# A change to a kernel

A Trainium2 kernel in Tile for eight cores. Each change is traced through the code before it is run; then its result is given, and at the end why.

## The inputs

From the reference program:

~~~python
kernel_name = 'mk_audio_tower_d1_tok_aud1d512_r4_9e9fda'
~~~

The reference program's inputs, by name, type and shape, before any split over the cores:

~~~text
x: bfloat16 [64, 5000]
L0_tok_weight: bfloat16 [16, 5000, 128]
L0_tok_bias: bfloat16 [16, 128]
L0_tok_mask: bfloat16 [5000, 128]
L0_ffn_gate_w: bfloat16 [8, 128]
L0_ffn_gate_b: bfloat16 [8]
L0_ffn_sw1: bfloat16 [2, 512, 128]
L0_ffn_sb1: bfloat16 [2, 512]
L0_ffn_sw2: bfloat16 [2, 128, 512]
L0_ffn_sb2: bfloat16 [2, 128]
L0_ffn_rw1: bfloat16 [8, 512, 128]
L0_ffn_rb1: bfloat16 [8, 512]
L0_ffn_rw2: bfloat16 [8, 128, 512]
L0_ffn_rb2: bfloat16 [8, 128]
~~~

## The kernel

This version passes the check below.

~~~python
import ml_dtypes
import numpy as np
import concourse.bass as bass
from concourse import mybir
from concourse.libnrt import PhysicalAddress, get_dma_mask_from_physical, logical_to_physical_core_id
BF = mybir.dt.bfloat16
F32 = mybir.dt.float32
I32 = mybir.dt.int32
U32 = mybir.dt.uint32
ALU = mybir.AluOpType
ACTF = mybir.ActivationFunctionType
GROUPS = [list(range(8))]
NB, NE, NG, ND = 64, 16, 625, 128
PG, JG = 125, 5
PM = 112
BIG = 1e30
def input_shard_spec():
    g = ("core_a", "core_b", "hbm")
    return {
        "x": (None, g),
        "L0_tok_weight": (None, g, None),
        "L0_tok_mask": (g, None),
    }
def _consts():
    a = np.zeros((128, 160), np.float32)
    a[:, :128] = np.eye(128)
    p = np.arange(128)[:, None]
    q = np.arange(32)[None, :]
    a[:, 128:] = np.where((p % 32) // 16 == q // 16, 0.0, BIG)
    b = np.zeros((64, 143), np.float32)
    for r in range(8):
        for i in range(8):
            b[r * 8 + i, 15 + 16 * i] = 1.0
    c = np.zeros((16, 128 + 512 + 128), np.float32)
    for e in range(16):
        c[e, e:128:16] = 1.0
    for k in range(4):
        c[k, 128 + k * 128 : 128 + (k + 1) * 128] = 1.0
    c[:, 640:] = 1.0
    return [m.astype(ml_dtypes.bfloat16) for m in (a, b, c)]
def kernel(tc, ins, outs):
    nc = tc.nc
    out = outs[0]
    x_d, w_d, m_d = ins["x"], ins["L0_tok_weight"], ins["L0_tok_mask"]
    ca_d, cb_d, cc_d = [nc.inline_tensor(m, name=f"kconst{i}") for i, m in enumerate(_consts())]
    with (
        tc.sbuf_pool(name="sb", bufs=1) as sb,
        tc.psum_pool(name="ps", bufs=1) as ps,
    ):
        def st(shape, dt, name):
            return sb.tile(shape, dt, name=name)
        def psA(name):
            return ps.tile([128, 1024], F32, name=name, tag="A", bufs=2)
        def psB(shape, dt, name):
            return ps.tile(shape, dt, name=name, tag="B", bufs=2)
        def psC(shape, dt, name):
            return ps.tile(shape, dt, name=name, tag="C", bufs=2)
        ca = st([128, 160], BF, "ca")
        cb = st([64, 143], BF, "cb")
        cc_ = st([16, 768], BF, "cc_")
        ident = ca[:, 0:128]
        x_s = st([64, NG], BF, "x_s")
        mask = st([PG, JG * 128], BF, "mask")
        wt = [st([PG, 4, JG * 128], BF, f"wt{q}") for q in range(4)]
        wm = [st([PG, 4, JG * 128], BF, f"wm{q}") for q in range(4)]
        part = [st([64, 512], BF, f"part{q}") for q in range(4)]
        got = [st([64, 512], BF, f"got{q}") for q in range(4)]
        fin = st([128, 8, 128], BF, "fin")
        xT = st([PG, JG, 64], BF, "xT")
        w1n = st([128, 10, 512], BF, "w1n")
        w2n = st([128, 10, 512], BF, "w2n")
        w1T = [st([128, 2, 4, 128], BF, f"w1T{i}") for i in range(5)]
        w2T = [st([128, 2, 4, 128], BF, f"w2T{i}") for i in range(5)]
        tokb = st([16, 128], BF, "tokb")
        b1n = st([10, 512], BF, "b1n")
        b1p = st([128, 10, 4], BF, "b1p")
        b1T = st([4, 10, 128], BF, "b1T")
        rb2 = st([1, 1024], BF, "rb2")
        sb2 = st([2, 128], BF, "sb2")
        gb = st([1, 8], BF, "gb")
        gw = st([8, 128], BF, "gw")
        gwT = st([128, 8], BF, "gwT")
        nc.gpsimd.memset(fin[:], 0.0)
        nc.gpsimd.dma_start(out=ca[:], in_=ca_d[:, :])
        nc.gpsimd.dma_start(out=cb[:], in_=cb_d[:, :])
        nc.gpsimd.dma_start(out=cc_[:], in_=cc_d[:, :])
        nc.sync.dma_start(out=x_s[:], in_=x_d[:, :])
        nc.scalar.dma_start(out=mask[0:PM, :], in_=m_d[0 : PM * JG, :].rearrange("(p j) d -> p (j d)", j=JG))
        nc.scalar.dma_start(out=mask[PM:PG, :], in_=m_d[PM * JG : NG, :].rearrange("(p j) d -> p (j d)", j=JG))
        for q in range(4):
            nc.sync.dma_start(
                out=wt[q][0:PM, :, :],
                in_=w_d[4 * q : 4 * q + 4, 0 : PM * JG, :].rearrange("e (p j) d -> p e (j d)", j=JG),
            )
            nc.scalar.dma_start(
                out=wt[q][PM:PG, :, :],
                in_=w_d[4 * q : 4 * q + 4, PM * JG : NG, :].rearrange("e (p j) d -> p e (j d)", j=JG),
            )
        nc.gpsimd.dma_start(out=tokb[:], in_=ins["L0_tok_bias"][:, :])
        nc.gpsimd.dma_start(out=gw[:], in_=ins["L0_ffn_gate_w"][:, :])
        nc.gpsimd.dma_start(out=gb[:], in_=ins["L0_ffn_gate_b"][:].rearrange("(a e) -> a e", a=1))
        nc.gpsimd.dma_start(out=b1n[0:2, :], in_=ins["L0_ffn_sb1"][:, :])
        nc.gpsimd.dma_start(out=b1n[2:10, :], in_=ins["L0_ffn_rb1"][:, :])
        nc.gpsimd.dma_start(out=rb2[:], in_=ins["L0_ffn_rb2"][:, :].rearrange("(a e) d -> a (e d)", a=1))
        nc.gpsimd.dma_start(out=sb2[:], in_=ins["L0_ffn_sb2"][:, :])
        for name, dst in (("w1", w1n), ("w2", w2n)):
            pass
        sw1, rw1, sw2, rw2 = (ins["L0_ffn_" + k] for k in ("sw1", "rw1", "sw2", "rw2"))
        def ld1(i0, i1, src):
            nc.sync.dma_start(
                out=w1n[:, i0:i1, :], in_=src.rearrange("e (p c) d -> p e (c d)", c=4)
            )
        def ld2(i0, i1, src):
            nc.sync.dma_start(out=w2n[:, i0:i1, :], in_=src.rearrange("e d f -> d e f"))
        ld1(0, 2, sw1[0:2, :, :])
        ld2(0, 2, sw2[0:2, :, :])
        for k in range(0, 8, 4):
            ld1(2 + k, 6 + k, rw1[k : k + 4, :, :])
            ld2(2 + k, 6 + k, rw2[k : k + 4, :, :])
        xps = psB([PG, JG, 64], BF, "xps")
        for j in range(JG):
            nc.tensor.transpose(xps[:, j, :], x_s[:, j : NG : JG], ident[0:64, 0:64])
        nc.vector.tensor_copy(xT[:], xps[:])
        h_ps = psB([128, 128], F32, "h_ps")
        nc.tensor.matmul(h_ps[:], cc_[0:16, 0:128], tokb[:], start=True, stop=False)
        with tc.collective(
            replica_groups=GROUPS, shared_outs=[g[:] for g in got] + [fin[:]], sems=5
        ) as cc:
            pp = None
            for q in range(4):
                nc.vector.tensor_tensor(
                    out=wm[q][:],
                    in0=wt[q][:],
                    in1=mask[:].unsqueeze(1).to_broadcast([PG, 4, JG * 128]),
                    op=ALU.mult,
                )
                if q % 2 == 0:
                    pp = psA(f"pp{q}")
                po = pp[0:64, (q % 2) * 512 : (q % 2 + 1) * 512]
                for j in range(JG):
                    nc.tensor.matmul(
                        po, xT[:, j, :], wm[q][:, :, j * 128 : (j + 1) * 128],
                        start=(j == 0), stop=(j == JG - 1),
                    )
                nc.scalar.copy(part[q][:], po)
                inc = cc.remote_dma_broadcast_einops(
                    got[q][:], part[q][:], remote_sem=cc.sems[q],
                    rearrange="R (S b) f -> S (R b) f", sizes=dict(S=8, b=8),
                )
                cc.wait_inc(cc.sems[q], inc, acquire=[got[q][:]])
                for k in range(4):
                    e = 4 * q + k
                    nc.tensor.matmul(
                        h_ps[:], cb[:, 15 - e : 143 - e], got[q][:, k * 128 : (k + 1) * 128],
                        start=False, stop=(e == 15),
                    )
            def stats(src, tag):
                bs = st([128, 6], F32, "bs" + tag)
                mv = st([128, 2], F32, "mv" + tag)
                nc.vector.bn_stats(out=bs[:], in_=src)
                nc.vector.bn_aggr(out=mv[:], in_=bs[:])
                return mv
            def rsqrt(v, n, tag):
                y = st([128, n], F32, "y" + tag)
                u = st([128, n], F32, "u" + tag)
                nc.vector.tensor_scalar(
                    out=y[:].bitcast(I32), in0=v.bitcast(I32), scalar1=-0.5, scalar2=1597463007.0,
                    op0=ALU.mult, op1=ALU.add,
                )
                for _ in range(3):
                    nc.vector.scalar_tensor_tensor(
                        out=u[:], in0=y[:], scalar=-0.5, in1=y[:], op0=ALU.mult, op1=ALU.mult
                    )
                    nc.vector.tensor_tensor(out=u[:], in0=u[:], in1=v, op=ALU.mult)
                    nc.vector.scalar_tensor_tensor(
                        out=y[:], in0=u[:], scalar=1.5, in1=y[:], op0=ALU.add, op1=ALU.mult
                    )
                return y
            mv1 = stats(h_ps[:], "1")
            h = st([128, 128], F32, "h")
            nc.scalar.copy(h[:], h_ps[:])
            v2 = st([128, 2], F32, "v2")
            nc.vector.tensor_scalar(out=v2[:, 0:1], in0=mv1[:, 1:2], scalar1=1e-5, scalar2=None, op0=ALU.add)
            nc.vector.tensor_scalar(out=v2[:, 1:2], in0=mv1[:, 1:2], scalar1=128.0, scalar2=None, op0=ALU.mult)
            y2 = rsqrt(v2[:], 2, "1")
            xl = st([128, 128], BF, "xl")
            nc.vector.tensor_scalar(
                out=xl[:], in0=h_ps[:], scalar1=mv1[:, 0:1], scalar2=y2[:, 0:1],
                op0=ALU.subtract, op1=ALU.mult,
            )
            nrm = st([128, 1], F32, "nrm")
            rn = st([128, 1], F32, "rn")
            nc.vector.tensor_scalar(
                out=nrm[:], in0=v2[:, 1:2], scalar1=y2[:, 1:2], scalar2=y2[:, 0:1],
                op0=ALU.mult, op1=ALU.mult,
            )
            nc.vector.tensor_scalar(out=nrm[:], in0=nrm[:], scalar1=1e-12, scalar2=None, op0=ALU.add)
            nc.vector.reciprocal(out=rn[:], in_=nrm[:])
            xn = st([128, 128], BF, "xn")
            nc.vector.tensor_scalar(out=xn[:], in0=xl[:], scalar1=rn[:], scalar2=None, op0=ALU.mult)
            xnT_ps = psB([128, 128], BF, "xnT_ps")
            nc.tensor.transpose(xnT_ps[:], xn[:], ident)
            xnT = st([128, 128], BF, "xnT")
            nc.vector.tensor_copy(xnT[:], xnT_ps[:])
            s_ps = psB([128, 32], F32, "s_ps")
            for g in range(4):
                sl = slice(32 * g, 32 * g + 32)
                nc.tensor.matmul(
                    s_ps[sl, :], xnT[:, sl], xnT[:, sl], start=True, stop=True, tile_position=(0, 32 * g)
                )
            s2 = st([128, 32], F32, "s2")
            nc.scalar.activation(s2[:], s_ps[:], ACTF.Square)
            ns = st([128, 32], F32, "ns")
            nmx = st([128, 1], F32, "nmx")
            nc.vector.tensor_tensor(out=ns[:], in0=ca[:, 128:160], in1=s2[:], op=ALU.subtract)
            nc.vector.tensor_reduce(out=nmx[:], in_=ns[:], op=ALU.min, axis=mybir.AxisListType.X)
            ew = st([128, 32], BF, "ew")
            rs = st([128, 1], F32, "rs")
            nc.scalar.activation(ew[:], ns[:], ACTF.Exp, bias=nmx[:], scale=-1.0, accum_out=rs[:])
            wT = st([128, 128], BF, "wT")
            nc.gpsimd.memset(wT[:], 0.0)
            for g in range(4):
                sl = slice(32 * g, 32 * g + 32)
                nc.vector.transpose(out=wT[sl, sl], in_=ew[sl, :])
            rr = st([128, 1], F32, "rr")
            nc.vector.reciprocal(out=rr[:], in_=rs[:])
            c_ps = psB([128, 128], F32, "c_ps")
            nc.tensor.matmul(c_ps[:], wT[:], xl[:], start=True, stop=True)
            h2 = st([128, 128], F32, "h2")
            nc.vector.scalar_tensor_tensor(
                out=h2[:], in0=c_ps[:], scalar=rr[:], in1=h[:], op0=ALU.mult, op1=ALU.add
            )
            mv2 = stats(h2[:], "2")
            v3 = st([128, 1], F32, "v3")
            nc.vector.tensor_scalar(out=v3[:], in0=mv2[:, 1:2], scalar1=1e-5, scalar2=None, op0=ALU.add)
            y3 = rsqrt(v3[:], 1, "2")
            t = st([128, 128], BF, "t")
            nc.vector.tensor_scalar(
                out=t[:], in0=h2[:], scalar1=mv2[:, 0:1], scalar2=y3[:], op0=ALU.subtract, op1=ALU.mult
            )
            tT_ps = psB([128, 128], BF, "tT_ps")
            nc.tensor.transpose(tT_ps[:], t[:], ident)
            tT = st([128, 128], BF, "tT")
            nc.vector.tensor_copy(tT[:], tT_ps[:])
            bp_ps = psB([128, 4, 10], BF, "bp_ps")
            for c in range(4):
                nc.tensor.transpose(bp_ps[:, c, :], b1n[:, c:512:4], ident[0:10, 0:10])
            nc.vector.tensor_copy(b1p[:].rearrange("p e c -> p c e"), bp_ps[:])
            for hf in range(2):
                bt_ps = psB([4, 5, 128], BF, "bt_ps")
                for k in range(5):
                    nc.tensor.transpose(bt_ps[:, k, :], b1p[:, hf * 5 + k, :], ident)
                nc.vector.tensor_copy(b1T[:, hf * 5 : hf * 5 + 5, :], bt_ps[:])
            gw_ps = psB([128, 8], BF, "gw_ps")
            nc.tensor.transpose(gw_ps[:], gw[:], ident[0:8, 0:8])
            nc.vector.tensor_copy(gwT[:], gw_ps[:])
            for i in range(5):
                tp = psC([128, 2, 4, 128], BF, "tp1")
                for k in range(2):
                    for c in range(4):
                        nc.tensor.transpose(tp[:, k, c, :], w1n[:, 2 * i + k, c * 128 : (c + 1) * 128], ident)
                nc.scalar.copy(w1T[i][:], tp[:])
                tp = psC([128, 2, 4, 128], BF, "tp2")
                for k in range(2):
                    for c in range(4):
                        nc.tensor.transpose(tp[:, k, c, :], w2n[:, 2 * i + k, c:512:4], ident)
                if i < 3:
                    nc.scalar.copy(w2T[i][:], tp[:])
                else:
                    nc.vector.tensor_copy(w2T[i][:], tp[:])
            ones = cc_[:, 640:768]
            lg_ps = psB([128, 8], F32, "lg_ps")
            nc.tensor.matmul(lg_ps[:], ones[0:1, :], gb[:], start=True, stop=False)
            nc.tensor.matmul(lg_ps[:], tT[:], gwT[:], start=False, stop=True)
            lg = st([128, 8], F32, "lg")
            nc.vector.tensor_copy(lg[:], lg_ps[:])
            top = st([128, 8], F32, "top")
            idx = st([128, 8], U32, "idx")
            nc.vector.max(out=top[:], in_=lg[:])
            nc.vector.max_index(out=idx[:], in_max=top[:], in_values=lg[:])
            idf = st([128, 2], F32, "idf")
            nc.vector.tensor_copy(idf[:], idx[:, 0:2])
            iota = st([128, 8], F32, "iota")
            nc.gpsimd.iota(iota[:], pattern=[[1, 8]], base=0, channel_multiplier=0, allow_small_or_imprecise_dtypes=True)
            hm = st([128, 1], F32, "hm")
            nc.vector.tensor_scalar(out=hm[:], in0=top[:, 0:1], scalar1=-0.5, scalar2=None, op0=ALU.mult)
            th = st([128, 8], F32, "th")
            nc.scalar.activation(th[:], top[:], ACTF.Tanh, bias=hm[:], scale=0.5)
            d1 = st([128, 8], F32, "d1")
            nc.vector.tensor_scalar(out=d1[:], in0=th[:], scalar1=-1.0, scalar2=1.0, op0=ALU.mult, op1=ALU.add)
            nc.vector.reciprocal(out=d1[:], in_=d1[:])
            pe = st([128, 8], F32, "pe")
            nc.vector.tensor_scalar(out=pe[:], in0=d1[:], scalar1=2.0, scalar2=-1.0, op0=ALU.mult, op1=ALU.add)
            se = st([128, 1], F32, "se")
            nc.vector.reduce_sum(out=se[:], in_=pe[:], axis=mybir.AxisListType.X)
            nc.vector.reciprocal(out=se[:], in_=se[:])
            pk = st([128, 2], F32, "pk")
            nc.vector.tensor_scalar(out=pk[:], in0=pe[:, 0:2], scalar1=se[:], scalar2=None, op0=ALU.mult)
            cw0 = st([128, 8], F32, "cw0")
            cw1 = st([128, 8], F32, "cw1")
            cw = st([128, 8], F32, "cw")
            for k, dst in ((0, cw0), (1, cw1)):
                nc.vector.tensor_scalar(
                    out=dst[:], in0=iota[:], scalar1=idf[:, k : k + 1], scalar2=pk[:, k : k + 1],
                    op0=ALU.is_equal, op1=ALU.mult,
                )
            nc.vector.tensor_tensor(out=cw[:], in0=cw0[:], in1=cw1[:], op=ALU.add)
            acc = st([128, 128], F32, "acc")
            res = st([128, 128], BF, "res")
            o_ps = None
            for i in range(5):
                hp = psA(f"hp{i}")
                for k in range(2):
                    e = 2 * i + k
                    nc.tensor.matmul(
                        hp[:, k * 512 : (k + 1) * 512], b1T[:, e, :], cc_[0:4, 128:640], start=True, stop=False
                    )
                    for c in range(4):
                        nc.tensor.matmul(
                            hp[:, k * 512 + c * 128 : k * 512 + (c + 1) * 128], w1T[i][:, k, c, :], tT[:],
                            start=False, stop=(c == 3),
                        )
                hg = sb.tile([128, 2, 4, 128], BF, name="hg", tag="hg", bufs=2)
                nc.scalar.activation(hg[:], hp[:].rearrange("p (k c t) -> p k c t", k=2, c=4), ACTF.Gelu)
                for k in range(2):
                    e = 2 * i + k
                    first = e != 1
                    if first:
                        o_ps = psC([128, 128], F32, "o_ps")
                        if e == 0:
                            nc.tensor.matmul(o_ps[:], ones[0:2, :], sb2[:], start=True, stop=False)
                        else:
                            nc.tensor.matmul(
                                o_ps[:], ones[0:1, :], rb2[:, (e - 2) * 128 : (e - 1) * 128], start=True, stop=False
                            )
                    for c in range(4):
                        nc.tensor.matmul(
                            o_ps[:], hg[:, k, c, :], w2T[i][:, k, c, :], start=False, stop=(c == 3 and e != 0)
                        )
                    if e == 1:
                        nc.vector.tensor_tensor(out=acc[:], in0=o_ps[:], in1=h2[:], op=ALU.add)
                    elif e > 1:
                        dst = res if e == 9 else acc
                        nc.vector.scalar_tensor_tensor(
                            out=dst[:], in0=o_ps[:], scalar=cw[:, e - 2 : e - 1], in1=acc[:],
                            op0=ALU.mult, op1=ALU.add,
                        )
            for arm in tc.SwitchCoreId([mybir.EngineType.Pool], n=256):
                rank = arm.logical % 8
                if rank:
                    node = arm.node_id_4
                    dst = PhysicalAddress.from_phys(
                        logical_to_physical_core_id(arm.logical - rank, node), node_id=node
                    )
                    mask_ = get_dma_mask_from_physical(arm.pa.phys, dst.phys)
                    cc.remote_dma(
                        fin[:, rank, :], res[:], remote_sem=cc.sems[4], pid=dst.pnc,
                        routing_id=dst.rid, dma_engine_mask=mask_,
                    )
                else:
                    node = arm.node_id_4
                    tot = 0
                    for r in range(1, 8):
                        s = logical_to_physical_core_id(arm.logical + r, node)
                        tot += bin(get_dma_mask_from_physical(s, arm.pa.phys)).count("1")
                    cc.wait_inc(cc.sems[4], tot, acquire=[fin[:]])
        outv = out[:, :, :].rearrange("(r b) e d -> (b e) r d", r=8)
        nc.sync.dma_start(out=outv[:, 0, :], in_=res[:])
        nc.scalar.dma_start(out=outv[:, 1:8, :], in_=fin[:, 1:8, :])
~~~

## The check

Each version is built for the chip and then run in the instruction-level simulator with its race detector on. The run must end, and the outputs must be finite and agree with the reference within bounds. A version can fail by a data race, a semaphore race, a deadlock, NaN or inf, wrong values, a read of memory that it has not written, or a refusal by the build. The simulator fills memory that was never written with NaN and refuses most reads of bytes that still belong to an earlier tile. Tile gives a tile its slot at its first write; tiles of one tag take their slots in the order in which the code first writes them, while other ready work may be reordered; a deadlock over slots is found when the kernel is built.

## Change 1, to the kernel above

~~~diff
--- before.py
+++ after.py
@@ -5,38 +5,46 @@
 from concourse.libnrt import PhysicalAddress, get_dma_mask_from_physical, logical_to_physical_core_id
 BF = mybir.dt.bfloat16
 F32 = mybir.dt.float32
-I32 = mybir.dt.int32
 U32 = mybir.dt.uint32
 ALU = mybir.AluOpType
 ACTF = mybir.ActivationFunctionType
+ENG = mybir.EngineType
+AX = mybir.AxisListType
 GROUPS = [list(range(8))]
-NB, NE, NG, ND = 64, 16, 625, 128
+NG = 625
 PG, JG = 125, 5
 PM = 112
 BIG = 1e30
+PIECES = ((0, 4), (4, 4), (8, 4), (12, 2), (14, 2))
 def input_shard_spec():
     g = ("core_a", "core_b", "hbm")
+    q = ("core_b", "hbm")
     return {
         "x": (None, g),
         "L0_tok_weight": (None, g, None),
         "L0_tok_mask": (g, None),
+        "L0_ffn_rw1": ("core_a", q, None),
+        "L0_ffn_rw2": ("core_a", None, q),
+        "L0_ffn_sw1": ("core_a", q, None),
+        "L0_ffn_sw2": ("core_a", None, q),
+        "L0_ffn_rb1": ("core_a", q),
+        "L0_ffn_sb1": ("core_a", q),
     }
 def _consts():
-    a = np.zeros((128, 160), np.float32)
+    a = np.zeros((128, 288), np.float32)
     a[:, :128] = np.eye(128)
     p = np.arange(128)[:, None]
     q = np.arange(32)[None, :]
-    a[:, 128:] = np.where((p % 32) // 16 == q // 16, 0.0, BIG)
-    b = np.zeros((64, 143), np.float32)
+    a[:, 128:160] = np.where((p % 32) // 16 == q // 16, 0.0, BIG)
+    a[:, 160:288] = np.eye(128) - 1.0 / 128
+    b = np.zeros((64, 143 + 8), np.float32)
     for r in range(8):
         for i in range(8):
             b[r * 8 + i, 15 + 16 * i] = 1.0
-    c = np.zeros((16, 128 + 512 + 128), np.float32)
+            b[r * 8 + i, 143 + i] = 1.0
+    c = np.zeros((16, 128), np.float32)
     for e in range(16):
         c[e, e:128:16] = 1.0
-    for k in range(4):
-        c[k, 128 + k * 128 : 128 + (k + 1) * 128] = 1.0
-    c[:, 640:] = 1.0
     return [m.astype(ml_dtypes.bfloat16) for m in (a, b, c)]
 def kernel(tc, ins, outs):
     nc = tc.nc
@@ -46,179 +54,204 @@
     with (
         tc.sbuf_pool(name="sb", bufs=1) as sb,
         tc.psum_pool(name="ps", bufs=1) as ps,
+        tc.manual_schedule(engines={ENG.PE, ENG.Activation, ENG.DVE, ENG.SP, ENG.Pool}),
     ):
         def st(shape, dt, name):
             return sb.tile(shape, dt, name=name)
-        def psA(name):
-            return ps.tile([128, 1024], F32, name=name, tag="A", bufs=2)
+        def psA(shape, dt, name):
+            return ps.tile(shape, dt, name=name, tag="A", bufs=2)
         def psB(shape, dt, name):
-            return ps.tile(shape, dt, name=name, tag="B", bufs=2)
-        def psC(shape, dt, name):
-            return ps.tile(shape, dt, name=name, tag="C", bufs=2)
-        ca = st([128, 160], BF, "ca")
-        cb = st([64, 143], BF, "cb")
-        cc_ = st([16, 768], BF, "cc_")
+            return ps.tile(shape, dt, name=name, tag="B", bufs=4)
+        ca = st([128, 288], BF, "ca")
+        cb = st([64, 151], BF, "cb")
+        cc_ = st([16, 128], BF, "cc_")
         ident = ca[:, 0:128]
+        bigm = ca[:, 128:160]
+        cent = ca[:, 160:288]
         x_s = st([64, NG], BF, "x_s")
         mask = st([PG, JG * 128], BF, "mask")
-        wt = [st([PG, 4, JG * 128], BF, f"wt{q}") for q in range(4)]
-        wm = [st([PG, 4, JG * 128], BF, f"wm{q}") for q in range(4)]
-        part = [st([64, 512], BF, f"part{q}") for q in range(4)]
-        got = [st([64, 512], BF, f"got{q}") for q in range(4)]
+        wt = st([PG, 16, JG * 128], BF, "wt")
+        wm = [st([PG, n, JG * 128], BF, f"wm{i}") for i, (_, n) in enumerate(PIECES)]
+        part = [st([64, n * 128], BF, f"part{i}") for i, (_, n) in enumerate(PIECES)]
+        got = [st([64, n * 128], BF, f"got{i}") for i, (_, n) in enumerate(PIECES)]
         fin = st([128, 8, 128], BF, "fin")
         xT = st([PG, JG, 64], BF, "xT")
-        w1n = st([128, 10, 512], BF, "w1n")
-        w2n = st([128, 10, 512], BF, "w2n")
-        w1T = [st([128, 2, 4, 128], BF, f"w1T{i}") for i in range(5)]
-        w2T = [st([128, 2, 4, 128], BF, f"w2T{i}") for i in range(5)]
+        w1n = st([128, 5, 128], BF, "w1n")
+        w2n = st([128, 5, 128], BF, "w2n")
+        w1c = st([128, 5, 128], BF, "w1c")
+        wsh = st([128, 5, 2, 128], BF, "wsh")
+        wall = [st([128, 8, 2, 128], BF, f"wall{k}") for k in range(5)]
         tokb = st([16, 128], BF, "tokb")
-        b1n = st([10, 512], BF, "b1n")
-        b1p = st([128, 10, 4], BF, "b1p")
-        b1T = st([4, 10, 128], BF, "b1T")
-        rb2 = st([1, 1024], BF, "rb2")
-        sb2 = st([2, 128], BF, "sb2")
-        gb = st([1, 8], BF, "gb")
+        b1n = st([5, 128], BF, "b1n")
+        b2s = st([10, 128], BF, "b2s")
         gw = st([8, 128], BF, "gw")
+        gwc = st([8, 128], BF, "gwc")
+        gb = st([8, 1], BF, "gb")
         gwT = st([128, 8], BF, "gwT")
-        nc.gpsimd.memset(fin[:], 0.0)
-        nc.gpsimd.dma_start(out=ca[:], in_=ca_d[:, :])
-        nc.gpsimd.dma_start(out=cb[:], in_=cb_d[:, :])
-        nc.gpsimd.dma_start(out=cc_[:], in_=cc_d[:, :])
-        nc.sync.dma_start(out=x_s[:], in_=x_d[:, :])
-        nc.scalar.dma_start(out=mask[0:PM, :], in_=m_d[0 : PM * JG, :].rearrange("(p j) d -> p (j d)", j=JG))
-        nc.scalar.dma_start(out=mask[PM:PG, :], in_=m_d[PM * JG : NG, :].rearrange("(p j) d -> p (j d)", j=JG))
-        for q in range(4):
-            nc.sync.dma_start(
-                out=wt[q][0:PM, :, :],
-                in_=w_d[4 * q : 4 * q + 4, 0 : PM * JG, :].rearrange("e (p j) d -> p e (j d)", j=JG),
-            )
+        wT = st([128, 128], BF, "wT")
+        t = st([128, 128], BF, "t")
+        eps = st([128, 1], F32, "eps")
+        iota = st([128, 8], F32, "iota")
+        cwe = st([128, 10], BF, "cwe")
+        nc.vector.memset(fin[:], 0.0)
+        with tc.collective(
+            replica_groups=GROUPS,
+            shared_outs=[g[:] for g in got] + [w[:] for w in wall] + [fin[:]],
+            sems=11,
+        ) as cc:
+            nc.sync.dma_start(out=mask[0:PM, :], in_=m_d[0 : PM * JG, :].rearrange("(p j) d -> p (j d)", j=JG))
+            nc.scalar.dma_start(out=x_s[:], in_=x_d[:, :])
             nc.scalar.dma_start(
-                out=wt[q][PM:PG, :, :],
-                in_=w_d[4 * q : 4 * q + 4, PM * JG : NG, :].rearrange("e (p j) d -> p e (j d)", j=JG),
-            )
-        nc.gpsimd.dma_start(out=tokb[:], in_=ins["L0_tok_bias"][:, :])
-        nc.gpsimd.dma_start(out=gw[:], in_=ins["L0_ffn_gate_w"][:, :])
-        nc.gpsimd.dma_start(out=gb[:], in_=ins["L0_ffn_gate_b"][:].rearrange("(a e) -> a e", a=1))
-        nc.gpsimd.dma_start(out=b1n[0:2, :], in_=ins["L0_ffn_sb1"][:, :])
-        nc.gpsimd.dma_start(out=b1n[2:10, :], in_=ins["L0_ffn_rb1"][:, :])
-        nc.gpsimd.dma_start(out=rb2[:], in_=ins["L0_ffn_rb2"][:, :].rearrange("(a e) d -> a (e d)", a=1))
-        nc.gpsimd.dma_start(out=sb2[:], in_=ins["L0_ffn_sb2"][:, :])
-        for name, dst in (("w1", w1n), ("w2", w2n)):
-            pass
-        sw1, rw1, sw2, rw2 = (ins["L0_ffn_" + k] for k in ("sw1", "rw1", "sw2", "rw2"))
-        def ld1(i0, i1, src):
-            nc.sync.dma_start(
-                out=w1n[:, i0:i1, :], in_=src.rearrange("e (p c) d -> p e (c d)", c=4)
-            )
-        def ld2(i0, i1, src):
-            nc.sync.dma_start(out=w2n[:, i0:i1, :], in_=src.rearrange("e d f -> d e f"))
-        ld1(0, 2, sw1[0:2, :, :])
-        ld2(0, 2, sw2[0:2, :, :])
-        for k in range(0, 8, 4):
-            ld1(2 + k, 6 + k, rw1[k : k + 4, :, :])
-            ld2(2 + k, 6 + k, rw2[k : k + 4, :, :])
-        xps = psB([PG, JG, 64], BF, "xps")
-        for j in range(JG):
-            nc.tensor.transpose(xps[:, j, :], x_s[:, j : NG : JG], ident[0:64, 0:64])
-        nc.vector.tensor_copy(xT[:], xps[:])
-        h_ps = psB([128, 128], F32, "h_ps")
-        nc.tensor.matmul(h_ps[:], cc_[0:16, 0:128], tokb[:], start=True, stop=False)
-        with tc.collective(
-            replica_groups=GROUPS, shared_outs=[g[:] for g in got] + [fin[:]], sems=5
-        ) as cc:
-            pp = None
-            for q in range(4):
+                out=mask[PM:PG, :], in_=m_d[PM * JG : NG, :].rearrange("(p j) d -> p (j d)", j=JG)
+            )
+            nc.scalar.dma_start(
+                out=wt[PM:PG, :, :], in_=w_d[:, PM * JG : NG, :].rearrange("e (p j) d -> p e (j d)", j=JG)
+            )
+            for e0, n in PIECES:
+                nc.sync.dma_start(
+                    out=wt[0:PM, e0 : e0 + n, :],
+                    in_=w_d[e0 : e0 + n, 0 : PM * JG, :].rearrange("e (p j) d -> p e (j d)", j=JG),
+                )
+            nc.sync.dma_start(out=w2n[:, 0:4, :], in_=ins["L0_ffn_rw2"].rearrange("e d f -> d e f"))
+            nc.sync.dma_start(out=w1n[:, 0:4, :], in_=ins["L0_ffn_rw1"].rearrange("e f d -> f e d"))
+            nc.sync.dma_start(out=w2n[:, 4:5, :], in_=ins["L0_ffn_sw2"].rearrange("e d f -> d e f"))
+            nc.sync.dma_start(out=w1n[:, 4:5, :], in_=ins["L0_ffn_sw1"].rearrange("e f d -> f e d"))
+            nc.gpsimd.dma_start(out=ca[:], in_=ca_d[:, :])
+            nc.gpsimd.dma_start(out=cb[:], in_=cb_d[:, :])
+            nc.gpsimd.dma_start(out=cc_[:], in_=cc_d[:, :])
+            nc.gpsimd.dma_start(out=tokb[:], in_=ins["L0_tok_bias"][:, :])
+            nc.gpsimd.dma_start(out=b1n[0:4, :], in_=ins["L0_ffn_rb1"][:, :])
+            nc.gpsimd.dma_start(out=b1n[4:5, :], in_=ins["L0_ffn_sb1"][:, :])
+            nc.gpsimd.dma_start(out=gw[:], in_=ins["L0_ffn_gate_w"][:, :])
+            nc.gpsimd.dma_start(out=gb[:], in_=ins["L0_ffn_gate_b"][:].rearrange("(e a) -> e a", a=1))
+            nc.gpsimd.dma_start(out=b2s[0:8, :], in_=ins["L0_ffn_rb2"][:, :])
+            nc.gpsimd.dma_start(out=b2s[8:10, :], in_=ins["L0_ffn_sb2"][:, :])
+            nc.gpsimd.memset(wT[:], 0.0)
+            nc.gpsimd.memset(t[:, 127:128], 1.0)
+            nc.gpsimd.memset(eps[:], 1e-5)
+            nc.gpsimd.memset(cwe[:, 8:10], 1.0)
+            nc.gpsimd.iota(
+                iota[:], pattern=[[1, 8]], base=0, channel_multiplier=0, allow_small_or_imprecise_dtypes=True
+            )
+            xps = psB([PG, JG, 64], BF, "xps")
+            for j in range(JG):
+                nc.tensor.transpose(xps[:, j, :], x_s[:, j : NG : JG], ident[0:64, 0:64])
+            nc.vector.tensor_copy(xT[:], xps[:])
+            h_ps = psB([128, 128], F32, "h_ps")
+            hT_ps = psB([128, 128], F32, "hT_ps")
+            nc.tensor.matmul(h_ps[:], cc_[:], tokb[:], start=True, stop=False)
+            nc.tensor.matmul(hT_ps[:], tokb[:], cc_[:], start=True, stop=True)
+            incs = {}
+            def gate_prep():
+                nc.vector.tensor_scalar(
+                    out=gwc[:], in0=gw[:], scalar1=gw[:, 127:128], scalar2=None, op0=ALU.subtract
+                )
+                nc.vector.tensor_copy(gwc[:, 127:128], gb[:])
+                gp = psB([128, 16], BF, "gp")
+                nc.tensor.transpose(gp[:, 0:8], gwc[:], ident[0:8, 0:8])
+                nc.tensor.transpose(gp[:, 8:13], b1n[:], ident[0:5, 0:5])
+                nc.vector.tensor_copy(gwT[:], gp[:, 0:8])
+                nc.vector.tensor_copy(w1c[:, :, 127:128], gp[:, 8:13].unsqueeze(2))
+            def produce(i):
+                e0, n = PIECES[i]
                 nc.vector.tensor_tensor(
-                    out=wm[q][:],
-                    in0=wt[q][:],
-                    in1=mask[:].unsqueeze(1).to_broadcast([PG, 4, JG * 128]),
+                    out=wm[i][:],
+                    in0=wt[:, e0 : e0 + n, :],
+                    in1=mask[:].unsqueeze(1).to_broadcast([PG, n, JG * 128]),
                     op=ALU.mult,
                 )
-                if q % 2 == 0:
-                    pp = psA(f"pp{q}")
-                po = pp[0:64, (q % 2) * 512 : (q % 2 + 1) * 512]
+                po = psA([64, n * 128], F32, f"po{i}")
                 for j in range(JG):
                     nc.tensor.matmul(
-                        po, xT[:, j, :], wm[q][:, :, j * 128 : (j + 1) * 128],
+                        po[:], xT[:, j, :], wm[i][:, :, j * 128 : (j + 1) * 128],
                         start=(j == 0), stop=(j == JG - 1),
                     )
-                nc.scalar.copy(part[q][:], po)
-                inc = cc.remote_dma_broadcast_einops(
-                    got[q][:], part[q][:], remote_sem=cc.sems[q],
+                nc.scalar.copy(part[i][:], po[:])
+                incs[i] = cc.remote_dma_broadcast_einops(
+                    got[i][:], part[i][:], remote_sem=cc.sems[i],
                     rearrange="R (S b) f -> S (R b) f", sizes=dict(S=8, b=8),
                 )
-                cc.wait_inc(cc.sems[q], inc, acquire=[got[q][:]])
-                for k in range(4):
-                    e = 4 * q + k
+            def consume(i):
+                e0, n = PIECES[i]
+                cc.wait_inc(cc.sems[i], incs[i], acquire=[got[i][:]])
+                for k in range(n):
+                    e = e0 + k
+                    g = got[i][:, k * 128 : (k + 1) * 128]
                     nc.tensor.matmul(
-                        h_ps[:], cb[:, 15 - e : 143 - e], got[q][:, k * 128 : (k + 1) * 128],
-                        start=False, stop=(e == 15),
-                    )
-            def stats(src, tag):
-                bs = st([128, 6], F32, "bs" + tag)
-                mv = st([128, 2], F32, "mv" + tag)
-                nc.vector.bn_stats(out=bs[:], in_=src)
-                nc.vector.bn_aggr(out=mv[:], in_=bs[:])
-                return mv
-            def rsqrt(v, n, tag):
-                y = st([128, n], F32, "y" + tag)
-                u = st([128, n], F32, "u" + tag)
-                nc.vector.tensor_scalar(
-                    out=y[:].bitcast(I32), in0=v.bitcast(I32), scalar1=-0.5, scalar2=1597463007.0,
-                    op0=ALU.mult, op1=ALU.add,
-                )
-                for _ in range(3):
-                    nc.vector.scalar_tensor_tensor(
-                        out=u[:], in0=y[:], scalar=-0.5, in1=y[:], op0=ALU.mult, op1=ALU.mult
-                    )
-                    nc.vector.tensor_tensor(out=u[:], in0=u[:], in1=v, op=ALU.mult)
-                    nc.vector.scalar_tensor_tensor(
-                        out=y[:], in0=u[:], scalar=1.5, in1=y[:], op0=ALU.add, op1=ALU.mult
-                    )
-                return y
-            mv1 = stats(h_ps[:], "1")
+                        hT_ps[:, e:128:16], g, cb[:, 143:151], start=False, stop=True, skip_group_check=True
+                    )
+                    nc.tensor.matmul(h_ps[:], cb[:, 15 - e : 143 - e], g, start=False, stop=(e == 15))
+            produce(0)
+            gate_prep()
+            produce(1)
+            consume(0)
+            produce(2)
+            consume(1)
+            produce(3)
+            consume(2)
+            produce(4)
+            consume(3)
+            nc.vector.tensor_tensor(
+                out=w1c[:, :, 0:127], in0=w1n[:, :, 0:127],
+                in1=w1n[:, :, 127:128].to_broadcast([128, 5, 127]), op=ALU.subtract,
+            )
+            wp2 = psA([128, 5, 128], BF, "wp2")
+            for k in range(5):
+                nc.tensor.transpose(wp2[:, k, :], w2n[:, k, :], ident)
+            nc.scalar.copy(wsh[:, :, 1, :], wp2[:])
+            wp1 = psA([128, 5, 128], BF, "wp1")
+            for k in range(5):
+                nc.tensor.transpose(wp1[:, k, :], w1c[:, k, :], ident)
+            consume(4)
+            bs1 = st([128, 6], F32, "bs1")
+            mv1 = st([128, 2], F32, "mv1")
+            hT = st([128, 128], BF, "hT")
+            nc.scalar.copy(hT[:], hT_ps[:])
+            nc.vector.bn_stats(out=bs1[:], in_=h_ps[:])
+            nc.vector.bn_aggr(out=mv1[:], in_=bs1[:])
             h = st([128, 128], F32, "h")
             nc.scalar.copy(h[:], h_ps[:])
-            v2 = st([128, 2], F32, "v2")
-            nc.vector.tensor_scalar(out=v2[:, 0:1], in0=mv1[:, 1:2], scalar1=1e-5, scalar2=None, op0=ALU.add)
-            nc.vector.tensor_scalar(out=v2[:, 1:2], in0=mv1[:, 1:2], scalar1=128.0, scalar2=None, op0=ALU.mult)
-            y2 = rsqrt(v2[:], 2, "1")
-            xl = st([128, 128], BF, "xl")
-            nc.vector.tensor_scalar(
-                out=xl[:], in0=h_ps[:], scalar1=mv1[:, 0:1], scalar2=y2[:, 0:1],
-                op0=ALU.subtract, op1=ALU.mult,
-            )
-            nrm = st([128, 1], F32, "nrm")
-            rn = st([128, 1], F32, "rn")
-            nc.vector.tensor_scalar(
-                out=nrm[:], in0=v2[:, 1:2], scalar1=y2[:, 1:2], scalar2=y2[:, 0:1],
-                op0=ALU.mult, op1=ALU.mult,
-            )
-            nc.vector.tensor_scalar(out=nrm[:], in0=nrm[:], scalar1=1e-12, scalar2=None, op0=ALU.add)
-            nc.vector.reciprocal(out=rn[:], in_=nrm[:])
-            xn = st([128, 128], BF, "xn")
-            nc.vector.tensor_scalar(out=xn[:], in0=xl[:], scalar1=rn[:], scalar2=None, op0=ALU.mult)
-            xnT_ps = psB([128, 128], BF, "xnT_ps")
-            nc.tensor.transpose(xnT_ps[:], xn[:], ident)
-            xnT = st([128, 128], BF, "xnT")
-            nc.vector.tensor_copy(xnT[:], xnT_ps[:])
-            s_ps = psB([128, 32], F32, "s_ps")
+            pq = st([128, 2], F32, "pq")
+            nc.scalar.activation(pq[:, 0:1], mv1[:, 1:2], ACTF.Sqrt, bias=eps[:])
+            nc.scalar.activation(pq[:, 1:2], mv1[:, 1:2], ACTF.Sqrt, scale=128.0)
+            nc.vector.tensor_copy(wsh[:, :, 0, :], wp1[:])
+            hC_ps = psB([128, 128], F32, "hC_ps")
+            nc.tensor.matmul(hC_ps[:], cent, hT[:], start=True, stop=True)
+            hC = st([128, 128], BF, "hC")
+            nc.vector.tensor_copy(hC[:], hC_ps[:])
+            for k in range(5):
+                incs[5 + k] = cc.remote_dma_broadcast_einops(
+                    wall[k][:].rearrange("p r a d -> p r (a d)"), wsh[:, k, :, :].rearrange("p a d -> p (a d)"),
+                    remote_sem=cc.sems[5 + k], repeat="R p f -> S p R f",
+                )
+            G = psB([128, 32], F32, "G")
             for g in range(4):
                 sl = slice(32 * g, 32 * g + 32)
-                nc.tensor.matmul(
-                    s_ps[sl, :], xnT[:, sl], xnT[:, sl], start=True, stop=True, tile_position=(0, 32 * g)
-                )
+                nc.tensor.matmul(G[sl, :], hC[:, sl], hC[:, sl], start=True, stop=True, tile_position=(0, 32 * g))
+            nc.vector.scalar_tensor_tensor(
+                out=pq[:, 1:2], in0=pq[:, 0:1], scalar=1e-12, in1=pq[:, 1:2], op0=ALU.mult, op1=ALU.add
+            )
+            rq = st([128, 2], F32, "rq")
+            nc.vector.reciprocal(out=rq[:], in_=pq[:])
+            rrow = st([128, 32], F32, "rrow")
+            nc.vector.transpose(out=rrow[:], in_=rq[:, 1:2].to_broadcast([128, 32]))
+            P = st([128, 32], F32, "P")
+            nc.vector.scalar_tensor_tensor(
+                out=P[:], in0=G[:], scalar=rq[:, 1:2], in1=rrow[:], op0=ALU.mult, op1=ALU.mult
+            )
             s2 = st([128, 32], F32, "s2")
-            nc.scalar.activation(s2[:], s_ps[:], ACTF.Square)
+            nc.vector.tensor_tensor(out=s2[:], in0=P[:], in1=P[:], op=ALU.mult)
             ns = st([128, 32], F32, "ns")
             nmx = st([128, 1], F32, "nmx")
-            nc.vector.tensor_tensor(out=ns[:], in0=ca[:, 128:160], in1=s2[:], op=ALU.subtract)
-            nc.vector.tensor_reduce(out=nmx[:], in_=ns[:], op=ALU.min, axis=mybir.AxisListType.X)
+            nc.vector.tensor_tensor(out=ns[:], in0=bigm, in1=s2[:], op=ALU.subtract)
+            nc.vector.tensor_reduce(out=nmx[:], in_=ns[:], op=ALU.min, axis=AX.X)
             ew = st([128, 32], BF, "ew")
             rs = st([128, 1], F32, "rs")
             nc.scalar.activation(ew[:], ns[:], ACTF.Exp, bias=nmx[:], scale=-1.0, accum_out=rs[:])
-            wT = st([128, 128], BF, "wT")
-            nc.gpsimd.memset(wT[:], 0.0)
+            xl = st([128, 128], BF, "xl")
+            nc.vector.tensor_scalar(
+                out=xl[:], in0=h[:], scalar1=mv1[:, 0:1], scalar2=rq[:, 0:1], op0=ALU.subtract, op1=ALU.mult
+            )
             for g in range(4):
                 sl = slice(32 * g, 32 * g + 32)
                 nc.vector.transpose(out=wT[sl, sl], in_=ew[sl, :])
@@ -230,140 +263,126 @@
             nc.vector.scalar_tensor_tensor(
                 out=h2[:], in0=c_ps[:], scalar=rr[:], in1=h[:], op0=ALU.mult, op1=ALU.add
             )
-            mv2 = stats(h2[:], "2")
-            v3 = st([128, 1], F32, "v3")
-            nc.vector.tensor_scalar(out=v3[:], in0=mv2[:, 1:2], scalar1=1e-5, scalar2=None, op0=ALU.add)
-            y3 = rsqrt(v3[:], 1, "2")
-            t = st([128, 128], BF, "t")
+            bs2 = st([128, 6], F32, "bs2")
+            mv2 = st([128, 2], F32, "mv2")
+            nc.vector.bn_stats(out=bs2[:], in_=h2[:])
+            nc.vector.bn_aggr(out=mv2[:], in_=bs2[:])
+            sd = st([128, 1], F32, "sd")
+            nc.scalar.activation(sd[:], mv2[:, 1:2], ACTF.Sqrt, bias=eps[:])
+            r2 = st([128, 1], F32, "r2")
+            nc.vector.reciprocal(out=r2[:], in_=sd[:])
             nc.vector.tensor_scalar(
-                out=t[:], in0=h2[:], scalar1=mv2[:, 0:1], scalar2=y3[:], op0=ALU.subtract, op1=ALU.mult
+                out=t[:, 0:127], in0=h2[:, 0:127], scalar1=mv2[:, 0:1], scalar2=r2[:],
+                op0=ALU.subtract, op1=ALU.mult,
             )
             tT_ps = psB([128, 128], BF, "tT_ps")
             nc.tensor.transpose(tT_ps[:], t[:], ident)
             tT = st([128, 128], BF, "tT")
             nc.vector.tensor_copy(tT[:], tT_ps[:])
-            bp_ps = psB([128, 4, 10], BF, "bp_ps")
-            for c in range(4):
-                nc.tensor.transpose(bp_ps[:, c, :], b1n[:, c:512:4], ident[0:10, 0:10])
-            nc.vector.tensor_copy(b1p[:].rearrange("p e c -> p c e"), bp_ps[:])
-            for hf in range(2):
-                bt_ps = psB([4, 5, 128], BF, "bt_ps")
-                for k in range(5):
-                    nc.tensor.transpose(bt_ps[:, k, :], b1p[:, hf * 5 + k, :], ident)
-                nc.vector.tensor_copy(b1T[:, hf * 5 : hf * 5 + 5, :], bt_ps[:])
-            gw_ps = psB([128, 8], BF, "gw_ps")
-            nc.tensor.transpose(gw_ps[:], gw[:], ident[0:8, 0:8])
-            nc.vector.tensor_copy(gwT[:], gw_ps[:])
-            for i in range(5):
-                tp = psC([128, 2, 4, 128], BF, "tp1")
-                for k in range(2):
-                    for c in range(4):
-                        nc.tensor.transpose(tp[:, k, c, :], w1n[:, 2 * i + k, c * 128 : (c + 1) * 128], ident)
-                nc.scalar.copy(w1T[i][:], tp[:])
-                tp = psC([128, 2, 4, 128], BF, "tp2")
-                for k in range(2):
-                    for c in range(4):
-                        nc.tensor.transpose(tp[:, k, c, :], w2n[:, 2 * i + k, c:512:4], ident)
-                if i < 3:
-                    nc.scalar.copy(w2T[i][:], tp[:])
-                else:
-                    nc.vector.tensor_copy(w2T[i][:], tp[:])
-            ones = cc_[:, 640:768]
             lg_ps = psB([128, 8], F32, "lg_ps")
-            nc.tensor.matmul(lg_ps[:], ones[0:1, :], gb[:], start=True, stop=False)
-            nc.tensor.matmul(lg_ps[:], tT[:], gwT[:], start=False, stop=True)
-            lg = st([128, 8], F32, "lg")
-            nc.vector.tensor_copy(lg[:], lg_ps[:])
+            nc.tensor.matmul(lg_ps[:], tT[:], gwT[:], start=True, stop=True)
             top = st([128, 8], F32, "top")
             idx = st([128, 8], U32, "idx")
-            nc.vector.max(out=top[:], in_=lg[:])
-            nc.vector.max_index(out=idx[:], in_max=top[:], in_values=lg[:])
             idf = st([128, 2], F32, "idf")
-            nc.vector.tensor_copy(idf[:], idx[:, 0:2])
-            iota = st([128, 8], F32, "iota")
-            nc.gpsimd.iota(iota[:], pattern=[[1, 8]], base=0, channel_multiplier=0, allow_small_or_imprecise_dtypes=True)
             hm = st([128, 1], F32, "hm")
-            nc.vector.tensor_scalar(out=hm[:], in0=top[:, 0:1], scalar1=-0.5, scalar2=None, op0=ALU.mult)
+            lg = st([128, 8], F32, "lg")
             th = st([128, 8], F32, "th")
-            nc.scalar.activation(th[:], top[:], ACTF.Tanh, bias=hm[:], scale=0.5)
-            d1 = st([128, 8], F32, "d1")
-            nc.vector.tensor_scalar(out=d1[:], in0=th[:], scalar1=-1.0, scalar2=1.0, op0=ALU.mult, op1=ALU.add)
-            nc.vector.reciprocal(out=d1[:], in_=d1[:])
-            pe = st([128, 8], F32, "pe")
-            nc.vector.tensor_scalar(out=pe[:], in0=d1[:], scalar1=2.0, scalar2=-1.0, op0=ALU.mult, op1=ALU.add)
-            se = st([128, 1], F32, "se")
-            nc.vector.reduce_sum(out=se[:], in_=pe[:], axis=mybir.AxisListType.X)
-            nc.vector.reciprocal(out=se[:], in_=se[:])
-            pk = st([128, 2], F32, "pk")
-            nc.vector.tensor_scalar(out=pk[:], in0=pe[:, 0:2], scalar1=se[:], scalar2=None, op0=ALU.mult)
-            cw0 = st([128, 8], F32, "cw0")
-            cw1 = st([128, 8], F32, "cw1")
             cw = st([128, 8], F32, "cw")
-            for k, dst in ((0, cw0), (1, cw1)):
-                nc.vector.tensor_scalar(
-                    out=dst[:], in0=iota[:], scalar1=idf[:, k : k + 1], scalar2=pk[:, k : k + 1],
-                    op0=ALU.is_equal, op1=ALU.mult,
-                )
-            nc.vector.tensor_tensor(out=cw[:], in0=cw0[:], in1=cw1[:], op=ALU.add)
+            def gate_a():
+                nc.vector.tensor_copy(lg[:], lg_ps[:])
+                nc.vector.max(out=top[:], in_=lg[:])
+                nc.vector.tensor_scalar(out=hm[:], in0=top[:, 0:1], scalar1=-0.5, scalar2=None, op0=ALU.mult)
+                nc.vector.max_index(out=idx[:], in_max=top[:], in_values=lg[:])
+                nc.vector.tensor_copy(idf[:], idx[:, 0:2])
+            def gate_b():
+                d1 = st([128, 8], F32, "d1")
+                pe = st([128, 8], F32, "pe")
+                se = st([128, 1], F32, "se")
+                pk = st([128, 2], F32, "pk")
+                cw0 = st([128, 8], F32, "cw0")
+                cw1 = st([128, 8], F32, "cw1")
+                nc.vector.tensor_scalar(out=d1[:], in0=th[:], scalar1=-1.0, scalar2=1.0, op0=ALU.mult, op1=ALU.add)
+                nc.vector.reciprocal(out=d1[:], in_=d1[:])
+                nc.vector.tensor_scalar(out=pe[:], in0=d1[:], scalar1=2.0, scalar2=-1.0, op0=ALU.mult, op1=ALU.add)
+                nc.vector.reduce_sum(out=se[:], in_=pe[:], axis=AX.X)
+                nc.vector.reciprocal(out=se[:], in_=se[:])
+                nc.vector.tensor_scalar(out=pk[:], in0=pe[:, 0:2], scalar1=se[:], scalar2=None, op0=ALU.mult)
+                for k, dst in ((0, cw0), (1, cw1)):
+                    nc.vector.tensor_scalar(
+                        out=dst[:], in0=iota[:], scalar1=idf[:, k : k + 1], scalar2=pk[:, k : k + 1],
+                        op0=ALU.is_equal, op1=ALU.mult,
+                    )
+                nc.vector.tensor_tensor(out=cw[:], in0=cw0[:], in1=cw1[:], op=ALU.add)
+                nc.vector.tensor_copy(cwe[:, 0:8], cw[:])
+            gate_a()
             acc = st([128, 128], F32, "acc")
             res = st([128, 128], BF, "res")
-            o_ps = None
-            for i in range(5):
-                hp = psA(f"hp{i}")
-                for k in range(2):
-                    e = 2 * i + k
-                    nc.tensor.matmul(
-                        hp[:, k * 512 : (k + 1) * 512], b1T[:, e, :], cc_[0:4, 128:640], start=True, stop=False
-                    )
-                    for c in range(4):
-                        nc.tensor.matmul(
-                            hp[:, k * 512 + c * 128 : k * 512 + (c + 1) * 128], w1T[i][:, k, c, :], tT[:],
-                            start=False, stop=(c == 3),
+            hgs = {}
+            def mm1(k):
+                cc.wait_inc(cc.sems[5 + k], incs[5 + k], acquire=[wall[k][:]])
+                hp = psA([128, 8, 128], F32, f"hp{k}")
+                for r in range(8):
+                    nc.tensor.matmul(hp[:, r, :], wall[k][:, r, 0, :], tT[:], start=True, stop=True)
+                hg = sb.tile([128, 8, 128], BF, name="hg", tag="hg", bufs=2)
+                nc.scalar.activation(hg[:], hp[:], ACTF.Gelu)
+                if k == 0:
+                    nc.scalar.activation(th[:], top[:], ACTF.Tanh, bias=hm[:], scale=0.5)
+                hgs[k] = hg
+            def mm2(k):
+                hg = hgs.pop(k)
+                if k < 4:
+                    o = psB([128, 2, 128], F32, f"o{k}")
+                    for a in range(2):
+                        for c in range(4):
+                            nc.tensor.matmul(
+                                o[:, a, :], hg[:, 4 * a + c, :], wall[k][:, 4 * a + c, 1, :],
+                                start=(c == 0), stop=(c == 3),
+                            )
+                    for a in range(2):
+                        e = 4 * a + k
+                        nc.vector.scalar_tensor_tensor(
+                            out=acc[:], in0=o[:, a, :], scalar=cw[:, e : e + 1],
+                            in1=(h2 if (k, a) == (0, 0) else acc)[:], op0=ALU.mult, op1=ALU.add,
                         )
-                hg = sb.tile([128, 2, 4, 128], BF, name="hg", tag="hg", bufs=2)
-                nc.scalar.activation(hg[:], hp[:].rearrange("p (k c t) -> p k c t", k=2, c=4), ACTF.Gelu)
-                for k in range(2):
-                    e = 2 * i + k
-                    first = e != 1
-                    if first:
-                        o_ps = psC([128, 128], F32, "o_ps")
-                        if e == 0:
-                            nc.tensor.matmul(o_ps[:], ones[0:2, :], sb2[:], start=True, stop=False)
-                        else:
-                            nc.tensor.matmul(
-                                o_ps[:], ones[0:1, :], rb2[:, (e - 2) * 128 : (e - 1) * 128], start=True, stop=False
-                            )
-                    for c in range(4):
-                        nc.tensor.matmul(
-                            o_ps[:], hg[:, k, c, :], w2T[i][:, k, c, :], start=False, stop=(c == 3 and e != 0)
-                        )
-                    if e == 1:
-                        nc.vector.tensor_tensor(out=acc[:], in0=o_ps[:], in1=h2[:], op=ALU.add)
-                    elif e > 1:
-                        dst = res if e == 9 else acc
-                        nc.vector.scalar_tensor_tensor(
-                            out=dst[:], in0=o_ps[:], scalar=cw[:, e - 2 : e - 1], in1=acc[:],
-                            op0=ALU.mult, op1=ALU.add,
-                        )
-            for arm in tc.SwitchCoreId([mybir.EngineType.Pool], n=256):
+                else:
+                    for r in range(8):
+                        nc.tensor.matmul(osh[:], hg[:, r, :], wall[k][:, r, 1, :], start=False, stop=(r == 7))
+                    nc.vector.tensor_tensor(out=res[:], in0=osh[:], in1=acc[:], op=ALU.add)
+            mm1(0)
+            gate_b()
+            mm1(1)
+            mm2(0)
+            mm1(2)
+            mm2(1)
+            cT_ps = psB([10, 128], BF, "cT_ps")
+            nc.tensor.transpose(cT_ps[:], cwe[:], ident)
+            cT = st([10, 128], BF, "cT")
+            nc.vector.tensor_copy(cT[:], cT_ps[:])
+            mm1(3)
+            osh = psB([128, 128], F32, "osh")
+            nc.tensor.matmul(osh[:], cT[:], b2s[:], start=True, stop=False)
+            mm2(2)
+            mm1(4)
+            mm2(3)
+            mm2(4)
+            for arm in tc.SwitchCoreId([ENG.Pool], n=256):
                 rank = arm.logical % 8
+                node = arm.node_id_4
                 if rank:
-                    node = arm.node_id_4
                     dst = PhysicalAddress.from_phys(
                         logical_to_physical_core_id(arm.logical - rank, node), node_id=node
                     )
                     mask_ = get_dma_mask_from_physical(arm.pa.phys, dst.phys)
                     cc.remote_dma(
-                        fin[:, rank, :], res[:], remote_sem=cc.sems[4], pid=dst.pnc,
+                        fin[:, rank, :], res[:], remote_sem=cc.sems[10], pid=dst.pnc,
                         routing_id=dst.rid, dma_engine_mask=mask_,
                     )
                 else:
-                    node = arm.node_id_4
                     tot = 0
                     for r in range(1, 8):
                         s = logical_to_physical_core_id(arm.logical + r, node)
                         tot += bin(get_dma_mask_from_physical(s, arm.pa.phys)).count("1")
-                    cc.wait_inc(cc.sems[4], tot, acquire=[fin[:]])
+                    cc.wait_inc(cc.sems[10], tot, acquire=[fin[:]])
         outv = out[:, :, :].rearrange("(r b) e d -> (b e) r d", r=8)
         nc.sync.dma_start(out=outv[:, 0, :], in_=res[:])
         nc.scalar.dma_start(out=outv[:, 1:8, :], in_=fin[:, 1:8, :])
~~~

### Trace

1. Hunks in order.
   - Constants: `ca` grows to 288 columns (`cent` at 160:288), `cb` to 151 (batch selector at 143:151), and `cc_` shrinks to 128.
   - `input_shard_spec`: FFN weights and first biases become sharded, experts by `core_a` and the 512 axis by `q`.
   - `manual_schedule` on five engines. PSUM tag A keeps 2 slots, B gets 4, C goes.
   - Tiles: one `wt`; five `wm`/`part`/`got`; `wsh`, `wall[5]`, `w1c`, `b2s`, `gwc`, `cwe`, `eps`. `sems=11`.
   - Loads move inside the collective; memsets and iota move to Pool, the `fin` memset to DVE.
   - `produce`/`consume`/`gate_prep` are interleaved, with `hT_ps` accumulated beside `h_ps`.
   - Weight transposes, then five weight broadcasts.
   - Similarity from `G`, square roots on ScalarE, LN bias folded into column 127.
   - `gate_a`, `gate_b`, `mm1`, `mm2`; final gather on `cc.sems[10]`.

2. PSUM space. The largest A tile is `hp{k}`, [128,8,128] F32 = 4096 bytes, two banks; two slots take four. B's largest is `o{k}`, 1024 bytes, one bank; four slots take four. The total is exactly eight banks. SBUF does not grow to matter: the old 10×512 pairs and their transposes go, and `wall` is 5×4096 = 20480 bytes.

3. Do the B slots close into a cycle? First writes run xps, h_ps, hT_ps, gp, hC_ps, G, c_ps, tT_ps, lg_ps, o0, o1, cT_ps, osh, o2, o3. hC_ps takes xps's slot (read by `xT`). G takes gp's, whose last reads, the copies into `gwT` and `w1c` in `gate_prep`, come earlier in the code. c_ps takes hT_ps's, read by the `hT` copy. osh follows lg_ps, read in `gate_a`. osh stays open through o2 and o3, which take the slots of o0 and o1, both consumed by then. No reader of a displaced tile is written after its displacer.

4. A slots: po0 to po4, wp2, wp1, hp0 to hp4. po2 needs the `part[0]` copy, and wp2 needs the `part[3]` copy; both stand earlier in ACT's order. hp0 needs wp2's copy, hp1 wp1's. `hg` with two buffers: hg2 takes hg0's slot and `mm2(0)` precedes `mm1(2)`; hg4 takes hg2's and `mm2(2)` precedes `mm1(4)`. Every tile dependency points backward in the code, so fixed engine order adds no cycle.

5. Can cores wait on each other for ever? Each core issues send 0, send 1, wait 0, send 2, wait 1, send 3, wait 2, send 4, wait 3, wait 4; sends 5–9 precede wait 5. Wait i always follows the core's own send i, and send i+1 needs only earlier waits. All cores run the same order, so induction over i closes it.

6. Semaphores: pieces use 0–4, `cc.sems[5 + k]` uses 5–9, the gather uses 10; eleven exist. Each has one broadcast, or the seven gather sends, and one wait per receiving core, so no foreign increment can fill a count. `part`, `wsh` and `res` are not rewritten after their sends.

7. `fin` is zeroed by DVE before `tc.collective`, which lists `fin[:]` in `shared_outs`. `got` and `wall` have no local writer to race, and each is fully covered by eight sources. The inside of the `repeat="R p f -> S p R f"` form is not printed; shapes agree: source [128,256], destination [128,8,256].

8. PSUM accumulation of `hT_ps`. The first matmul, `start=True`, writes all 128 columns: tokb.T @ cc_ is [d, token]. Then `hT_ps[:, e:128:16]` takes g.T @ `cb[:, 143:151]`, eight columns. For e=0 they are 0,16,…,112; e=7, 7,…,119; e=15, 15,…,127. The Trainium skill's PSUM page says a matmul without `first_mm` adds where bits are set; the first matmul set every column, and `h_ps`'s opening sits in another bank. The sum survives.

9. Other shared banks. `o{k}` runs group a=0 to its end before a=1's `start=True` clears bits, leaving data. `hp` holds only single-matmul groups. DVE reads come after both groups, and Tile orders same-bank pairs of engines, including ACT's and DVE's reads of `h_ps`.

10. `gp[:, 8:13]` is a bf16 transpose with five outputs. Does the odd count damage anything? The PSUM page says it writes word pairs and zeroes the half-word after the last. The start is byte 16, aligned; the extra zero lands at column 13 of a 16-column tile. Reads take only 0:8 and 8:13. Harmless.

11. Operand legality. `scalar1=gw[:, 127:128]` is a bf16 pointer scalar; the VectorE page allows it at its own dtype. Pool touches only SBUF. DVE's multi-input operations take at most one PSUM tensor (`G`, `c_ps`, `o`, `osh`). `nc.vector.transpose(out=rrow[:], ...)` is 32×32 blockwise, giving rrow[p,q] = rq[32(p//32)+q]; the Trainium skill does not say whether 4-byte data is accepted there.

12. Shapes of shards. Three two-way axes would give rw1 [4,128,128], sw1 [1,128,128], rb1 [4,128], matching `w1n[:, 0:4, :]`, `4:5` and b1n's five rows. Axis sizes and rank order are not printed. Chunk order inside a half is irrelevant since w1, w2 and b1 are cut alike and summed; only r//4 = `core_a` matters, for `e = 4 * a + k`.

13. FFN algebra. `t` columns sum to zero over 128, so t127 = −Σ others, and Σ w_d t_d = Σ_{d<127}(w_d − w127)t_d. `w1c[:, :, 0:127]` holds the differences, column 127 the bias, `t[:, 127:128]` is 1.0. The gate does likewise: `gwc` column 127 becomes 0, then `gb`. wp1 is [d,f] as hp's lhsT; wp2 is [f,d]. First trip k=0: hg chunks 0–3 use expert 0, 4–7 expert 4. Middle k=2: 2 and 6. k=4 sums both shared experts. `cwe` columns 8:10 are 1.0, matching `b2s` rows 8:10, so osh's opening matmul gives every second bias. Extra bf16 rounding could flip a near-tied top-2 pick, but it is the size of existing rounding.

14. Similarity. `cent` = I − 1/128, exact in bf16 (127/128 fits), is symmetric; hC is centred h, transposed. xn = hc/(sqrt(128 var) + 1e-12·sd), and pq[:,1:2] becomes exactly that before the reciprocal. P = G·rq·rrow, then squared as before. `xl` uses mean and rq[:,0:1]. Signs of `ns`, `nmx`, `scale=-1.0` are unchanged.

15. First reads. `mask` and `wt` are filled at 0:112 and 112:125; `t`, `wT`, `cwe`, `b2s`, `w1c` are complete before their transposes or matmuls. `th` is written in `mm1(0)` before `gate_b`; `osh` before `mm2(4)`; `acc` starts from `h2` at (0,0). `res` is written once, before the sends.

16. Weighing: no fault was found. The riskiest new access is the `wall` read in `mm1`, closed by `cc.wait_inc(cc.sems[5 + k], incs[5 + k], acquire=[wall[k][:]])`. What remains open is unseen: the axis order of the sharding, the 4-byte transpose, and rounding of the folded gate weights. The forecast is a pass.

Verdict before the run: it passes the check (chance of passing: 79 in 100).

### Result

The version passed the check.

## Why change 1 passed

A near version read memory that it had not written, or went out of bounds:

~~~text
concourse.bass_interp.WorkerFailure: Worker process crashed during simulation: 2 (exit code 1), 3 (exit code 1), 4 (exit code 1), 5 (exit code 1), 6 (exit code 1), 7 (exit code 1), 8 (exit code 1)
Worker 2 raised RuntimeError: Attempt to read data for sbuf tensor fin_123 (id: 27) accessed memory that's uninitialized
(The other workers' errors are in this exception's `raised`, and on stderr.)
~~~

From that version to this one:

~~~diff
--- before.py
+++ after.py
@@ -94,4 +94,5 @@
         iota = st([128, 8], F32, "iota")
         cwe = st([128, 10], BF, "cwe")
+        nc.vector.memset(fin[:], 0.0)
         with tc.collective(
             replica_groups=GROUPS,
~~~

The easiest place to break is the output store `nc.scalar.dma_start(out=outv[:, 1:8, :], in_=fin[:, 1:8, :])`, which every core runs. In the printed code only rank 0 receives gathered slices: the sends in the `if rank:` arm all aim at `arm.logical - rank`. On the other seven ranks no remote write fills `fin`, so the local `nc.vector.memset(fin[:], 0.0)` is the only writer of the `fin` slices that they store.

The wait does not help there. `cc.wait_inc(cc.sems[10], tot, acquire=[fin[:]])` stands in rank 0's arm; the join after the arms pads the other arms' count, which releases the store but writes no bytes.

The near version lacks exactly that memset, and worker 2 stopped on reading `fin_123` as "uninitialized". Seven workers, 2 to 8, are listed as crashed; likely they are the seven nonzero ranks and worker 1 is rank 0, though the message prints no ranks. The rule that memory must be written before a read comes from the check and this message.

Zeroing before `tc.collective`, with `fin[:]` in `shared_outs`, also keeps the zeros ahead of the arrivals, as the race-free run agrees. On rank 0 the store waits for all seven sends' count. The memset moved from Pool to DVE, and its coverage of all eight slices stayed whole.

On a chip. No chip run of this version is shown, and a pass in the simulator leaves that open.

The trace in hindsight. Step 7 came nearest: it names the zeroing of `fin`, but not the store on seven ranks that needs it, and step 15's list of first reads omits `fin` altogether. Step 16 ranks `wall` as riskiest, whereas the near run shows `fin`.

Step 1 is false in "memsets and iota move to Pool": `wT`'s memset and the iota were already `nc.gpsimd` in the old code and only moved earlier. It is also false in "LN bias folded into column 127": what goes into that column is the first FFN biases (`b1n`, into `w1c`) and the gate bias (`gb`, into `gwc`), as step 13 has it; the code loads no LayerNorm bias.

Step 12 rests on unprinted axis sizes and rank order; step 13's rounding remark is a guess. The pass settles, for the simulator, that the shards fit, that the 4-byte `nc.vector.transpose` is accepted, and that the folded gate weights stay within bounds on the test's inputs.

To carry over. When a change re-places the zeroing of a gather buffer that only one rank receives but every rank stores, check that each other rank still writes every slice it reads; a padded wait writes nothing.
